# A change to a kernel

A Trainium2 kernel in raw Bass. Each change is traced through the code before it is run; then its result is given, and at the end why.

## The inputs

From the reference program:

~~~python
kernel_name = 'mk_seq_preln_d1_jaxref_r8_7ce3b1'
~~~

The reference program's inputs, by name, type and shape:

~~~text
L0_attn_x: float32 [4, 1024, 128]
L0_attn_Wqkv: float32 [128, 384]
L0_attn_Wout: float32 [128, 128]
L0_ffn_group_centroids: float32 [8, 128]
L0_ffn_expert_centroids: float32 [32, 128]
L0_ffn_bias: float32 [32]
L0_ffn_wg: float32 [32, 128, 256]
L0_ffn_wu: float32 [32, 128, 256]
L0_ffn_wd: float32 [32, 256, 128]
L0_ffn_sg: float32 [128, 256]
L0_ffn_su: float32 [128, 256]
L0_ffn_sd: float32 [256, 128]
~~~

## The kernel

This version passes the check below. Parts that the changes do not touch are left out, as marked.

~~~python
from collections import namedtuple
from contextlib import ExitStack
import concourse.bass as bass
from concourse import mybir
F32 = mybir.dt.float32
F32R = mybir.dt.float32r
BF16 = mybir.dt.bfloat16
U32 = mybir.dt.uint32
ALU = mybir.AluOpType
ACT = mybir.ActivationFunctionType
AX = mybir.AxisListType
P = 128
H, DH, WIN = 16, 8, 64
HALF = DH // 2
STRIP = 64
NS = P // STRIP
NG = H // NS
NPART = 6
Q_SLOTS = ((0, 1, 3), (3, 1, 2), (5, 1, 1))
K_SLOTS = ((1, 2, 3), (0, 4, 2), (2, 1, 1))
PEN_ROW = NPART * DH
PW = 2 * P
NX = 4
NU = PW // P * H // 4
NEG = -1e30
NE, NGR, TOPG, TOPK = 32, 8, 4, 4
EPG = NE // NGR
FF = 256
EPS = 1e-5
Tile = namedtuple("Tile", "n half b")
def tile_of(half, b):
    return Tile(2 * half + b, half, b)
def constants(N, T):
    import numpy as np
    cap = max(1, int(N / NE * TOPK * 1.25))
    p = np.arange(P)
    theta = (1.0 / np.float32(10000.0) ** (np.arange(HALF, dtype=np.float32) / np.float32(HALF))).astype(np.float32)
    dim = p // H
    freq = (np.arange(T).astype(np.float32)[None, :] * theta[dim % HALF][:, None]).astype(np.float32)
    sign = np.where(dim < HALF, -1.0, 1.0)[:, None]
    kb = np.arange(P)[None, :]
    head_rows = np.zeros((P, NG), np.float32)
    for s in range(NS):
        for part in range(2):
            head_rows[STRIP * s + part * NG:STRIP * s + (part + 1) * NG] = np.eye(NG)
    fields = {
        "ident": np.eye(P),
        "before": (p[:, None] < p[None, :]),
        "maskq": np.where((kb > p[:, None] % WIN) & (kb <= p[:, None] % WIN + WIN), 0.0, NEG),
        "eye2": (kb % WIN == p[:, None] % WIN),
        "head_rows": head_rows,
        "zero": np.zeros((P, 1)),
        "pen": np.where(p % STRIP == PEN_ROW, NEG, 0.0)[:, None],
        "numbers": np.tile(np.arange(NE), (P, 1)),
        "first": np.tile(np.arange(NE) * (cap // P), (P, 1)),
        "limit": np.tile((np.arange(NE) + 1) * cap, (P, 1)),
        "pair": ((p[:, None, None] * (N // P) + np.arange(N // P)[None, :, None]) * TOPK + np.arange(TOPK)).reshape(P, -1),
        "cos": np.cos(freq),
        "sin": np.sin(freq) * sign,
    }
    at, where = 0, {}
    for name, a in fields.items():
        where[name] = (at, a.shape[1])
        at += a.shape[1]
    return np.concatenate([np.asarray(a, np.float32) for a in fields.values()], 1), where, cap
def block_kernel(nc, x, w_qkv, w_out, group_c, expert_c, bias, w_g, w_u, w_d, s_g, s_u, s_d, const, out, where, cap):
    BT, T, D = x.shape
    N = BT * T
    NT = N // P
    NP = N // PW
    NSLOT = NE * cap
    ST = cap // P
    ROW = D + 2
    OOB = float(1 << 20)
    QK_SCALE = float(DH) ** -0.5
    CH = cap // 2
    TAB = where["cos"][0]
    NM = N // 512
    DRAIN = 3
    EARLY = 6
    NR = 16
    CSTEPS = 2
    SUMS = NT // 2
    PE_SUMS = tuple(range(2, SUMS, 3))
    DVE_SUMS = tuple(q for q in range(SUMS) if q not in PE_SUMS)
    GROUPS = ((0, 2), (2, 4), (4, 12), (12, 20), (20, 28), (28, 32))
    def group_of(n):
        return [g for g, (first, last) in enumerate(GROUPS) if first <= 2 * n < last][0]
    NB = 3
    NZERO = 32
    FILL_ROWS = (0, 64, P)
    NFILL = 16
    FIRST_FILLS = 0
    assert FILL_ROWS[1] * ST >= PW
    assert D == P and cap % P == 0 and NT % 2 == 0 and H * DH == D and T % PW == 0 and T // PW == NX
    x_v = x.rearrange("b (t p) d -> p (b t) d", p=P)
    out_v = out.rearrange("b (t p) d -> p (b t) d", p=P)
    slots_d = nc.dram_tensor("expert_slots", [NSLOT, ROW], F32, kind="Internal").ap()
    pairs_d = nc.dram_tensor("pair_results", [N * TOPK, D], F32, kind="Internal").ap()
    q_d = nc.dram_tensor("rotated_queries", [NP, NPART, DH, NS, NG * PW], BF16, kind="Internal").ap()
    k_d = nc.dram_tensor("rotated_keys", [NP, NPART, DH, NS, NG * (WIN + PW)], BF16, kind="Internal").ap()
    slots_v = slots_d.rearrange("(e p j) c -> e p (j c)", p=P, j=ST)
    pairs_v = pairs_d.rearrange("(p t k) d -> t p (k d)", p=P, k=TOPK)
    with ExitStack() as ctx:
        def sb(name, shape, dt=F32, stack=None):
            return (stack or ctx).enter_context(nc.sbuf_tensor(name, shape, dt))
        def sem(name):
            return ctx.enter_context(nc.semaphore(name))
        bank_pairs = [ctx.enter_context(nc.psum_tensor(f"banks{i}", [P, 2, 512], F32)) for i in range(4)]
        bank = [bank_pairs[i // 2][:, i % 2] for i in range(8)]
        x_all = sb("x_all", [P, NT, D])
        xT_all = sb("xT_all", [P, WIN + N])
        xfT_all = xT_all[:, WIN:WIN + N]
        cst = sb("cst", [P, TAB])
        def field(name):
            at, n = where[name]
            return cst[:, at:at + n]
        ident = field("ident")
        numbers = field("numbers")
        pair = field("pair")
        wqkv = sb("wqkv", [P, 3 * D])
        wp = sb("wp", [P, 2, D])
        wsw = sb("wsw", [P, 2, D])
        wout = sb("wout", [P, D])
        ident_b = sb("ident_b", [P, P], BF16)
        before_b = sb("before_b", [P, P], BF16)
        ones_b = sb("ones_b", [P, P], BF16)
        maskq_b = sb("maskq_b", [P, P], BF16)
        eye2_b = sb("eye2_b", [P, P], BF16)
        pick = sb("pick", [P, NG, P], BF16)
        mT = sb("mT", [P, PW], BF16)
        cent = sb("cent", [NGR + NE, D])
        cent_sq = sb("cent_sq", [NGR + NE, D])
        cent_n = sb("cent_n", [NGR + NE, 4])
        centT = sb("centT", [P, NGR + NE])
        bias_b = sb("bias_b", [P, NE])
        mhalf = sb("mhalf", [P, 8])
        powers = sb("powers", [P, 3, 2])
        st1 = sb("st1", [P, NT, 6])
        st2 = sb("st2", [P, 2, 6])
        mv1 = sb("mv1", [P, NT, 2])
        mv2 = sb("mv2", [P, 2, 2, 2])
        ve1 = sb("ve1", [P, NT])
        pn = sb("pn", [P, NT])
        off1 = sb("off1", [P, NT])
        pin = sb("pin", [P, 3, 2])
        pout = sb("pout", [P, 2, 3, 2])
        off2 = sb("off2", [P, 2])
        unit = sb("unit", [P, 2])
        xn = sb("xn", [P, 2, D])
        ta = sb("ta", [P, 2, PW])
        tb = sb("tb", [P, 2, PW])
        rr = sb("rr", [P, 2, PW])
        r1 = sb("r1", [P, 2, PW])
        parts = sb("parts", [P, 2, 3, 2, WIN + PW], BF16)
        tabs = sb("tabs", [P, 2, T])
        mx = sb("mx", [P, 2, NS, NG])
        mp = sb("mp", [P, 2, NS, STRIP], BF16)
        pvT = sb("pvT", [P, 2, 512])
        rec = sb("rec", [P, 2, H])
        on = sb("on", [P, 2, D])
        oT = sb("oT", [P, PW])
        xfe = sb("xfe", [P, NB, 2, TOPK, ROW])
# ... lines 164 to 206 left out
        zeroed cent_sum cent_len cent_unit centT_done centT_evac casts pick_cast fills swapped strip_fill strip_pen key_lead
        st1_done mv1_done ve1_ready n_pow off1_ready xn_ready xnT_done xnT_evac proj_done rope_c rope_s rope_sum split_hi split_rest split_mid split_lo
        qk_written v_done v_evac v_prev vals_zero p1_scores p1_reduced negm mT_done mT_evac
        p2_scores exp_done pv_done pv_evac pvT_done recip onorm oT_done oT_evac wout_done x1_ready ln2 powers_set w_pow off2_ready unit_ready xf_ready xf_copied
# ... lines 211 to 213 left out
        S = namedtuple("Semaphores", names)(*[sem(n) for n in names])
# ... lines 215 to 222 left out
        def wait(eng, s, value):
            if not (isinstance(value, int) and value < 1):
                eng.wait_ge(s, value)
        def hold(eng):
            eng.nop(nofuse=True)
        def attention_steps(step):
            for tau in range(-1, NP + 6):
                step(*[tau - k if 0 <= tau - k < NP else None for k in (-1, 0, 2, 3, 4, 5, 6)])
        def lagged_steps(eng, step, count, ahead):
            FIRST = 3
            LAST = FIRST + (count - 1 - FIRST) // 2 * 2
            lags = range(-1 if ahead else 0, 2)
            def straight(n):
                step(*[tile_of((n - k) // 2, (n - k) % 2) if 0 <= n - k < count else None for k in lags])
# ... lines 237 to 245 left out
        def _(sp):
# ... lines 247 to 253 left out
            def load_wgu(e, c):
                sp.dma_start(wgu[:, c, 0], w_g[e]).then_inc(wgu_arrived[c], 16)
                sp.dma_start(wgu[:, c, 1], w_u[e]).then_inc(wgu_arrived[c], 16)
            def load_wdn(e, c):
                sp.dma_start(wdn[:, c], w_d[e].rearrange("(h p) n -> p h n", p=P)).then_inc(wdn_arrived[c], 16)
            def load_slots(e, c):
                sp.dma_start(xg[:, c].rearrange("p j c -> p (j c)"), slots_v[e]).then_inc(xg_arrived[c], 16)
            def zero_pairs(i):
                per = NT // NZERO
                sp.dma_start(pairs_d.rearrange("(p t k) d -> p t (k d)", p=P, k=TOPK)[:, i * per:(i + 1) * per],
                             zero[:, :].unsqueeze(1).broadcast_to([P, per, TOPK * D])).then_inc(S.zeroed, 16)
            def fill_slots(piece):
                part, i = piece // NFILL, piece % NFILL
                per = NE // NFILL
                lo, hi = FILL_ROWS[part:part + 2]
                rows = slots_v[i * per:(i + 1) * per, lo:hi].rearrange("e (q r) c -> q e (r c)", r=2)
                sp.dma_start(rows, xg[0:(hi - lo) // 2, :, :, :].rearrange("p r j c -> p (r j c)").unsqueeze(1)
                             .broadcast_to([(hi - lo) // 2, per, 2 * ST * ROW])).then_inc(filled[part], 16)
            def write_part(m, a):
                for w, (to, (first, step, count), lead) in enumerate(((q_d, Q_SLOTS[a], WIN), (k_d, K_SLOTS[a], 0))):
                    if w and a == 0:
                        sp.wait_ge(S.key_lead, m + 1)
                    rows = to[m, first:first + step * (count - 1) + 1:step].rearrange("n d s (g t) -> (d s g) n t", g=NG)
                    sp.dma_start(rows, parts[:, m % 2, a, w, lead:].unsqueeze(1)
                                 .broadcast_to([P, count, WIN + PW - lead])).then_inc(S.qk_written, 16)
# ... lines 279 to 282 left out
            def next_piece():
                piece = next(pieces, None)
                if piece is None:
                    return
                if piece < 2 * NFILL:
                    fill_slots(piece)
                else:
                    if piece == 2 * NFILL:
                        sp.wait_ge(S.zero_done, 1)
                    zero_pairs(piece - 2 * NFILL)
            sp.wait_ge(S.strip_fill, 2)
            for m in range(NP):
                sp.wait_ge(S.split_hi, m + 1)
                write_part(m, 0)
                if m:
# ... lines 298 to 327 left out
            def reload(e, c):
                sp.wait_ge(S.xgT_done, 2 * (e - 1))
                sp.wait_ge(S.ypair_ready, e - 1)
                load_slots(e, c)
                sp.wait_ge(S.wgu_lo, e - 1)
                load_wgu(e, c)
            def reload_down(e, c):
                sp.wait_ge(S.y_evac, ST * (e - 1))
                load_wdn(e, c)
# ... lines 337 to 344 left out
            for b in range(2):
                sp.wait_ge(y_sent[b], 16 * ST * (NE // 2))
            sp.wait_ge(S.zeroed, 16 * NZERO)
            pairs_in = pairs_d.rearrange("(p t k) d -> p t (k d)", p=P, k=TOPK)
            def load_results(q):
                c = q % (NR // 2)
                sp.dma_start(results[c].rearrange("p t k d -> p (t k d)"),
                             pairs_in[:, 2 * q:2 * q + 2, :].rearrange("p t c -> p (t c)")).then_inc(r_arrived[c], 16)
            for q in range(NR // 2):
                load_results(q)
            for q in range(NR // 2, NT // 2):
                freed = q - NR // 2
                if freed in PE_SUMS:
                    sp.wait_ge(S.sum_done, PE_SUMS.index(freed) + 1)
                else:
                    sp.wait_ge(S.comb_step, CSTEPS * (DVE_SUMS.index(freed) + 1))
                load_results(q)
        @block.gpsimd
        def _(pool):
            g = nc.gpsimd
            g.memset(mhalf[:, :], -0.5).then_inc(S.cent_len, 1)
            g.memset(powers[:, 0], -0.5).then_inc(S.powers_set, 1)
            g.memset(powers[:, 1], 0.5).then_inc(S.powers_set, 1)
            g.memset(powers[:, 2], -0.5).then_inc(S.powers_set, 1)
            g.memset(xg[:, :, :, 0:D], 0.0).then_inc(S.fill_done, 1)
            g.memset(xg[:, :, :, D:D + 1], OOB).then_inc(S.fill_done, 1)
            g.memset(xg[:, :, :, D + 1:ROW], 0.0).then_inc(S.fill_done, 1)
            g.memset(qS[:, :, :, :].rearrange("p x g t -> p (x g t)").bitcast(F32), 1.0019378662109375).then_inc(S.strip_fill, 1)
            def first_power(group):
                first, last = GROUPS[group]
                pool.wait_ge(S.ve1_ready, group + 1)
                pool.wait_ge(S.cent_len, 1)
                g.tensor_tensor(pn[:, first:last], ve1[:, first:last], mhalf[:, 0:last - first], ALU.pow).then_inc(S.n_pow, 1)
            first_power(0)
            first_power(1)
            pool.wait_ge(S.cent_sum, 1)
            g.tensor_scalar(cent_n[:, 1:2], cent_n[:, 0:1], 1e-24, None, ALU.max).then_inc(S.cent_len, 1)
            pool.wait_ge(S.cent_len, 2)
            g.tensor_tensor(cent_n[:, 2:3], cent_n[:, 1:2], mhalf[0:NGR + NE, 0:1], ALU.pow).then_inc(S.cent_len, 1)
            g.memset(kS[:, :, :, :].rearrange("p x g t -> p (x g t)").bitcast(F32), 0.0).then_inc(S.strip_fill, 1)
            def step(n, f, p, s, w, r, z):
                y = z - 1 if z is not None and 0 < z and z - 1 + 4 < NP else None
                def dispatch(m, j, k):
                    g.indirect_dma_start(
                        out=slots_d, out_offset=bass.IndirectOffsetOnAxis(ap=sidx[:, m % NB, j, k:k + 1], axis=0),
                        in_=xfe[:, m % NB, j, k, :], in_offset=None, bounds_check=NSLOT - 1,
                        oob_is_err=False).then_inc(dispatched[m % NB], 16)
                def paced(maxima_done):
                    if p is not None:
                        pool.wait_ge(S.p1_reduced, NU * p + maxima_done)
                        hold(pool)
                if f is not None and f < 3:
                    first_power(f + 2)
                if f == 0:
                    g.memset(zero[:, :], 0.0).then_inc(S.zero_done, 1)
                    g.memset(xT_all[:, 0:WIN], 0.0).then_inc(S.fills, 1)
                    g.memset(mp[:, :, :, :], 0.0).then_inc(S.fills, 1)
                    g.memset(vals[:, :, :, :, :, :].rearrange("p x j b h c -> p (x j b h c)"), 0.0).then_inc(S.vals_zero, 1)
                    pool.wait_ge(S.vals_zero, 1)
                    g.memset(vals[:, :, :, :, :, DH:DH + 1], 1.0).then_inc(S.fills, 1)
                if f == 2:
                    first_power(5)
                def counted():
                    pool.wait_ge(S.sel_ready, r + 1)
                    if r == 0:
                        pool.wait_ge(S.casts, 6)
                    wait(pool, S.acc_ready, r)
                    m = marks[:, r % 2]
                    g.tensor_tensor(sum2[:, :], m[:, 1], m[:, 2], ALU.add).then_inc(S.marks_added, 1)
                    pool.wait_ge(S.marks_added, r + 1)
                    wait(pool, S.pos_done, r)
                    g.tensor_tensor(marks[:, 1 - r % 2, 0], m[:, 0], sum2[:, :], ALU.add).then_inc(S.acc_ready, 1)
                def ready(m):
                    if m < len(FILL_ROWS) - 1:
                        pool.wait_ge(filled[m], 16 * NFILL)
                    pool.wait_ge(S.xf_copied, m + 1)
                    pool.wait_ge(S.xf_ready, 2 * m + 2)
                    pool.wait_ge(S.gate_done, 2 * m + 2)
                    pool.wait_ge(S.slot_ready, m + 1)
                    hold(pool)
                def behind(signal, value):
                    pool.wait_ge(signal, value)
                    hold(pool)
                def lengths_raised():
                    pool.wait_ge(S.ln2, 6 * w + 6)
                    if w == 0:
                        pool.wait_ge(S.powers_set, 3)
                    wait(pool, S.xf_ready, 2 * (w - 1))
                    wait(pool, S.unit_ready, w - 1)
                    g.tensor_tensor(pout[:, w % 2], pin[:, :, :], powers[:, :, :], ALU.pow).then_inc(S.w_pow, 1)
                if p is None and z is not None:
                    if y is not None:
                        dispatch(y, 1, 0)
                        dispatch(y, 1, 1)
                        behind(S.exp_done, NU * s + 2)
                        dispatch(y, 1, 2)
                        dispatch(y, 1, 3)
                    ready(z)
                    dispatch(z, 0, 0)
                    if s is not None:
                        behind(S.exp_done, NU * s + 4)
                    elif w is not None:
                        behind(S.oT_evac, w + 1)
                    dispatch(z, 0, 1)
                    if w is not None:
                        behind(S.x1_ready, w + 1)
                    dispatch(z, 0, 2)
                    if w is not None:
                        lengths_raised()
                    elif r is not None:
                        behind(S.sc_ready, r + 1)
                    dispatch(z, 0, 3)
                    if s is not None:
                        behind(S.exp_done, NU * s + 6)
                    dispatch(z, 1, 0)
                    if s is not None:
                        behind(S.exp_done, NU * s + 8)
                    dispatch(z, 1, 1)
                    if r is not None:
                        counted()
                    for k in range(2, TOPK):
                        dispatch(z, 1, k)
                    return
                if y is not None:
                    behind(S.slot_ready, z + 1)
                    dispatch(y, 1, 0)
                    paced(4)
                    dispatch(y, 1, 1)
                    if f is not None:
                        behind(S.rope_sum, f + 1)
                    elif s is not None:
                        behind(S.exp_done, NU * s + 4)
                    dispatch(y, 1, 2)
                    paced(6)
                    dispatch(y, 1, 3)
                if z is not None:
                    ready(z)
                    if w is not None:
                        behind(S.x1_ready, w + 1)
                    dispatch(z, 0, 0)
                    if f is not None:
                        behind(S.split_mid, f + 1)
                    else:
                        behind(S.exp_done, NU * s + 6)
                    dispatch(z, 0, 1)
                if w is not None:
                    lengths_raised()
                if z is not None:
                    dispatch(z, 0, 2)
                if r is not None:
                    counted()
                if z is not None:
                    dispatch(z, 0, 3)
            attention_steps(step)
            pool.wait_ge(S.zeroed, 16 * NZERO)
            def scatter(e, c, more):
                pool.wait_ge(S.yidx_ready, e + 1)
                for j in range(ST):
                    if j == 3 and more:
                        pool.wait_ge(S.h_mul, 4 * e + 8)
                    pool.wait_ge(S.y_evac, ST * e + (j + 1))
                    hold(pool)
                    g.indirect_dma_start(
                        out=pairs_d, out_offset=bass.IndirectOffsetOnAxis(ap=yidx[:, c, j:j + 1], axis=0),
                        in_=yout[:, c, j, :], in_offset=None, bounds_check=N * TOPK - 1,
                        oob_is_err=False).then_inc(y_sent[c], 16)
            with pool.Fori(0, NE // 2 - 1) as i:
                for c in range(2):
                    scatter(2 * i + c, c, True)
            scatter(NE - 2, 0, True)
            scatter(NE - 1, 1, False)
        @block.scalar
        def _(act):
            a = nc.scalar
            act.dma_start(wqkv[:, :], w_qkv).then_inc(S.wqkv_loaded, 16)
            act.dma_start(cent[0:NGR, :], group_c).then_inc(S.cent_loaded, 16)
            act.dma_start(cent[NGR:NGR + NE, :], expert_c).then_inc(S.cent_loaded, 16)
            act.dma_start(wout[:, :], w_out).then_inc(S.attn_w_loaded, 16)
            act.dma_start(bias_b[:, :], bias.rearrange("(o e) -> o e", o=1).broadcast_to([P, NE]))\
               .then_inc(S.attn_w_loaded, 16)
            def shared_silu(m, halves=(0, 1)):
                for h in halves:
                    act.wait_ge(S.sh_gu, 4 * m + (2 * h + 1))
                    wait(act, S.sh_down, m - 1)
                    a.activation(sact[:, m % 2, h], bank[h][:, :], ACT.Silu).then_inc(S.sh_act, 1)
            def step(n, f, p, s, w, r, z):
                def exponentials(j, c):
                    if s is not None:
                        wait(act, S.pv_done, 2 * (s - 1) + (j + 1))
                        for st in range(NS):
                            u = 4 * j + NS * c + st
                            act.wait_ge(S.p2_scores, NU * s + (u + 1))
                            a.activation(pt[:, u], bank[2 + st][:, :], ACT.Exp, scale=QK_SCALE).then_inc(S.exp_done, 1)
                def values_out(m, j):
                    if m is not None:
                        act.wait_ge(S.pv_done, 2 * m + (j + 1))
                        wait(act, S.pvT_done, 2 * m - 1 + j)
                        a.copy(pvT[:, j], bank[6][:, :]).then_inc(S.pv_evac, 1)
                def turned_out():
                    act.wait_ge(S.xfT_done, r + 1)
                    a.copy(xfT_all[:, r * PW:(r + 1) * PW], bank[5][:, 0:PW]).then_inc(S.xfT_evac, 1)
                def middle():
                    if f is not None:
                        act.wait_ge(S.split_rest, f + 1)
                        a.copy(parts[:, f % 2, 1, :, WIN:], r1[:, :, :]).then_inc(S.split_mid, 1)
                def norm_out(m):
                    act.wait_ge(S.xnT_done, m + 1)
                    a.copy(xT_all[:, WIN + m * PW:WIN + (m + 1) * PW], bank[5][:, 0:PW]).then_inc(S.xnT_evac, 1)
                values_out(w, 1)
                if f is not None and f not in (1, 2):
                    norm_out(f)
                if n is not None:
                    act.wait_ge(S.off1_ready, group_of(n) + 1)
                    wait(act, S.xnT_done, n)
                    for t in (2 * n, 2 * n + 1):
                        a.activation(xn[:, t % 2], x_all[:, t, :], ACT.Identity, bias=off1[:, t:t + 1], scale=pn[:, t:t + 1])\
# ... lines 561 to 588 left out
                if f is not None:
# ... lines 590 to 598 left out
                    if f == 0:
# ... lines 600 to 602 left out
                        a.copy(centT[:, :], bank[0][:, 0:NGR + NE]).then_inc(S.centT_evac, 1)
                    act.wait_ge(S.rope_sum, f + 1)
                    wait(act, S.qk_written, 16 * 6 * (f - 1))
                    a.copy(parts[:, f % 2, 0, :, WIN:], rr[:, :, :]).then_inc(S.split_hi, 1)
                if f == 0 or f == 1:
                    norm_out(f + 1)
# ... lines 609 to 617 left out
                values_out(s, 0)
                if r is not None and w != NP - 1:
                    turned_out()
                if w == NP - 1:
# ... lines 622 to 652 left out
                def silu(ch):
                    for h in range(2):
                        act.wait_ge(S.gu_done, 8 * e.n + (4 * ch + 2 * h + 1))
                        a.activation(hact[:, e.b, h, ch * CH:(ch + 1) * CH], bank[2 + h][:, 0:CH], ACT.Silu)\
                         .then_inc(S.h_act, 1)
# ... lines 658 to 689 left out
        def _(pe):
# ... lines 691 to 693 left out
            def shared_gate_up(m, halves=(0, 1)):
                if m == 0 and 0 in halves:
                    pe.wait_ge(S.w_loaded, 16 * 3)
                    pe.wait_ge(S.p1_reduced, NU * NP)
# ... lines 698 to 706 left out
            def shared_down(m):
                pe.wait_ge(S.sh_mul, 2 * m + 2)
                if m == 0:
                    pe.wait_ge(S.onorm, NP)
                if m == 1:
                    pe.wait_ge(S.x1_ready, NP)
                wait(pe, S.sh_added, m - 1)
                for j in range(4):
                    for h in range(2):
                        last = mm(bank[6 + m % 2][:, j * D:(j + 1) * D], sact[:, m % 2, h, j * P:(j + 1) * P], sdw[:, h, :],
                                  start=(h == 0), stop=(h == 1))
                last.then_inc(S.sh_down, 1)
            def step(n, f, p, s, w, r, z):
# ... lines 720 to 746 left out
                def second_scores(j, c):
# ... lines 748 to 765 left out
                    for i in range(4):
                        for hb in range(2):
                            for st in range(NS):
                                rows = slice(STRIP * st, STRIP * (st + 1))
                                at = j * P + hb * WIN
                                last = mm(bank[2 + st][:, i * P + hb * WIN:i * P + (hb + 1) * WIN],
                                          kS[rows, s % NX, 4 * c + i, at:at + P],
                                          qS[rows, s % NX, 4 * c + i, at:at + WIN], start=False,
                                          stop=(i == 3 and hb == 1), skip_group_check=True)
                                if i == 3 and hb == 1:
                                    last.then_inc(S.p2_scores, 1)
                def weighted_values(m, j, c):
# ... lines 778 to 793 left out
                def norm_turned():
                    pe.wait_ge(S.xn_ready, 2 * f + 2)
                    if z is not None:
                        pe.wait_ge(S.sc_ready, z + 1)
                    wait(pe, S.rope_s, f)
                    for j in range(2):
                        last = nc.tensor.transpose(bank[5][:, j * P:(j + 1) * P], xn[:, j], ident)
                    last.then_inc(S.xnT_done, 1)
                def projection_swapped():
                    pe.wait_ge(S.xnT_evac, f + 1)
                    if f == 0:
                        pe.wait_ge(S.swapped, 6)
                    for c in range(2):
                        last = mm(bank[5][:, c * PW:(c + 1) * PW], wsw[:, c], xT_all[:, WIN + f * PW:WIN + (f + 1) * PW],
                                  start=True, stop=True)
                    last.then_inc(S.proj_done, 1)
                def projection():
                    if z is not None:
                        pe.wait_ge(S.pos_read, z + 1)
                    if s is not None:
                        pe.wait_ge(S.v_evac, 3 * s + 3)
                    wait(pe, S.rope_c, f)
                    for c in range(2):
                        last = mm(bank[4][:, c * PW:(c + 1) * PW], wp[:, c], xT_all[:, WIN + f * PW:WIN + (f + 1) * PW],
# ... lines 818 to 823 left out
                def tokens_turned():
                    pe.wait_ge(S.xf_ready, 2 * r + 2)
                    if f is not None:
                        pe.wait_ge(S.rope_s, f + 1)
                    if z is not None:
                        pe.wait_ge(S.sc_ready, z + 1)
                    for j in range(2):
                        last = nc.tensor.transpose(bank[5][:, j * P:(j + 1) * P], xfe[:, r % NB, j, 0, 0:D], ident)
                    last.then_inc(S.xfT_done, 1)
                def routed():
                    pe.wait_ge(S.xfT_evac, r + 1)
                    for j in range(2):
                        at = PW + j * (NGR + NE)
                        last = mm(bank[5][:, at:at + NGR + NE], xfT_all[:, r * PW + j * P:r * PW + (j + 1) * P],
                                  centT[:, :], start=True, stop=True)
                    last.then_inc(S.router_done, 1)
                if f is not None and s is None:
                    norm_turned()
                    projection_swapped()
# ... lines 843 to 845 left out
                if w is not None:
                    weighted_values(w, 1, 1)
                if f is not None and s is not None:
                    norm_turned()
                if s is not None:
# ... lines 851 to 875 left out
                if r == NP - 1:
                    shared_down(0)
                    shared_gate_up(1, (1,))
                if f is not None and s is not None:
                    projection_swapped()
                if p is not None:
                    first_scores(0, 1)
                if f is not None and s is not None:
                    projection()
                if s is not None:
# ... lines 886 to 914 left out
                if p is not None:
                    if f is not None:
                        pe.wait_ge(S.rope_c, f + 1)
                    if z is not None:
                        pe.wait_ge(S.pos_read, z + 1)
# ... lines 920 to 925 left out
                if p is not None:
                    first_scores(1, 1)
                if r is not None and w != NP - 1:
                    routed()
                if r == NP - 1:
# ... lines 931 to 954 left out
                def gate_up(ch):
                    for h in range(2):
                        for w in range(2):
                            wait(pe, (S.h_act, S.h_mul)[w],
                                 4 * e.n + (2 * ch + h - 1) if not isinstance(e.n, int) or e.n else 2 * ch + h - 1)
                            for wp, xp in ((0, 0), (0, 1), (1, 0)):
                                last = mm(bank[2 + 2 * w + h][:, 0:CH],
                                          wgu_parts[:, e.b, wp, w, h * P:(h + 1) * P],
                                          xgT_parts[:, e.b, xp, ch * CH:(ch + 1) * CH],
                                          start=(wp + xp == 0), stop=(wp == 1))
                            last.then_inc(S.gu_done, 1)
# ... lines 966 to 1010 left out
        def _(dve):
            v = nc.vector
            v.memset(ones_b[:, :], 1.0).then_inc(S.casts, 1)
            def statistics(first, last):
                for t in range(first, last):
                    v.bn_stats(st1[:, t], x_all[:, t, :]).then_inc(S.st1_done, 1)
                for t in range(first, last):
                    dve.wait_ge(S.st1_done, t + 1)
                    hold(dve)
                    v.bn_aggr(mv1[:, t], st1[:, t]).then_inc(S.mv1_done, 1)
            def variances(group):
                first, last = GROUPS[group]
                dve.wait_ge(S.mv1_done, last)
                var = mv1[:, first:last, 1]
                v.scalar_tensor_tensor(ve1[:, first:last], var, EPS, var, ALU.add, ALU.max).then_inc(S.ve1_ready, 1)
            def offsets(group):
                first, last = GROUPS[group]
                dve.wait_ge(S.n_pow, group + 1)
                v.scalar_tensor_tensor(off1[:, first:last], mv1[:, first:last, 0], -1.0, pn[:, first:last], ALU.mult, ALU.mult)\
                 .then_inc(S.off1_ready, 1)
            dve.wait_ge(S.x_first, 16)
            statistics(*GROUPS[0])
            variances(0)
            dve.wait_ge(S.wqkv_loaded, 16)
            for w in range(2):
                given = wqkv[:, w * D:(w + 1) * D].rearrange("p (g s c i) -> p c i s g", s=NS, c=2, i=HALF)
                into = wsw[:, w].rearrange("p (c i s g) -> p c i s g", c=2, i=HALF, s=NS)
                for c in range(2):
                    v.tensor_copy(into[:, c], given[:, 1 - c]).then_inc(S.swapped, 1)
                v.tensor_copy(wp[:, w].rearrange("p (d s g) -> p d s g", s=NS, g=NG),
                              wqkv[:, w * D:(w + 1) * D].rearrange("p (g s d) -> p d s g", s=NS, d=DH))\
                 .then_inc(S.swapped, 1)
            offsets(0)
            statistics(*GROUPS[1])
            variances(1)
            dve.wait_ge(S.const_loaded, 16)
            for copy in (v.tensor_copy(ident_b[:, :], ident),
                         v.tensor_copy(before_b[:, :], field("before")),
                         v.tensor_copy(maskq_b[:, :], field("maskq")),
                         v.tensor_copy(eye2_b[:, :], field("eye2")),
                         v.tensor_copy(marks[:, 0, 0], field("first"))):
                copy.then_inc(S.casts, 1)
            offsets(1)
            def shared_product(m, halves=(0, 1)):
                for h in halves:
                    dve.wait_ge(S.sh_act, 2 * m + (h + 1))
                    dve.wait_ge(S.sh_gu, 4 * m + (2 * h + 2))
                    v.tensor_tensor(sact[:, m % 2, h], sact[:, m % 2, h], bank[2 + h][:, :], ALU.mult).then_inc(S.sh_mul, 1)
            def shared_add(m):
                dve.wait_ge(S.sh_down, m + 1)
                xs = x_all[:, 4 * m:4 * m + 4, :]
                v.tensor_tensor(xs, xs, bank[6 + m % 2][:, :].rearrange("p (t d) -> p t d", d=D), ALU.add)\
                 .then_inc(S.sh_added, 1)
            def step(n, f, p, s, w, r, z):
                row = lambda t: x_all[:, t, :]
                by_group = lambda ap: ap.rearrange("p j (g e) -> p j g e", g=NGR)
                by_head = lambda bk: bk[:, :].rearrange("p (h d) -> p h d", h=H)
                def maxima(j, c):
                    dve.wait_ge(S.p1_scores, NU * p + 4 * j + NS * (c + 1))
                    v.tensor_reduce(mx[:, j, :, 4 * c:4 * c + 4], bank_pairs[0][:, :, :].rearrange("p s (c j) -> p s c j", c=4),
                                    AX.X, ALU.max).then_inc(S.p1_reduced, NS)
                top = mx[:, :, :, :].rearrange("p j s g -> p (j s) g")
                minus_part = lambda part: mp[:, :, :, part * NG:(part + 1) * NG].rearrange("p j s g -> p (j s) g")
                def minus():
                    dve.wait_ge(S.p1_reduced, NU * (p + 1))
                    wait(dve, S.mT_done, p)
                    if p == 0:
                        dve.wait_ge(S.fills, 3)
                    v.tensor_scalar(minus_part(0), top, -1.0, None, ALU.mult).then_inc(S.negm, 1)
                    dve.wait_ge(S.negm, 2 * p + 1)
                    v.scalar_tensor_tensor(minus_part(1), top, -1.0, minus_part(0), ALU.mult,
                                           ALU.subtract).then_inc(S.negm, 1)
                def rotate():
                    at = f % NX * PW
                    if f == 0:
                        dve.wait_ge(S.x_next, 16)
                    if f == 1:
                        dve.wait_ge(S.x_loaded, 16)
                    group = GROUPS[f + 2] if f < 2 else None
                    if f == 0:
                        statistics(group[0], group[0] + 5)
                    if f == 0:
                        dve.wait_ge(S.tab_loaded, 16)
                    for q, (t, bk, done) in ((1, (tb, bank[5], S.rope_s)), (0, (ta, bank[4], S.rope_c))):
                        dve.wait_ge(S.proj_done, 2 * f + 2 - q)
                        v.tensor_tensor(t[:, :, :], bk[:, :].rearrange("p (c t) -> p c t", c=2),
                                        tabs[:, q:q + 1, at:at + PW].broadcast_to([P, 2, PW]), ALU.mult).then_inc(done, 1)
                        if group and q:
                            begin = group[0] + (5 if f == 0 else 0)
                            statistics(begin, begin + 2)
                    dve.wait_ge(S.rope_c, f + 1)
                    dve.wait_ge(S.rope_s, f + 1)
                    wait(dve, S.split_hi, f)
                    v.tensor_tensor(rr[:, :, :], ta[:, :, :], tb[:, :, :], ALU.add).then_inc(S.rope_sum, 1)
                    if f == 0:
                        statistics(group[0] + 7, group[1])
                        variances(2)
                    if f == 1:
                        statistics(group[0] + 2, group[0] + 5)
                def rest():
                    dve.wait_ge(S.split_hi, f + 1)
                    wait(dve, S.split_mid, f)
                    v.tensor_tensor(r1[:, :, :], rr[:, :, :], parts[:, f % 2, 0, :, WIN:], ALU.subtract).then_inc(S.split_rest, 1)
                    if f == 1:
                        statistics(GROUPS[3][0] + 5, GROUPS[3][1])
                def low():
                    dve.wait_ge(S.split_mid, f + 1)
                    wait(dve, S.qk_written, 16 * 6 * (f - 1))
                    v.tensor_tensor(parts[:, f % 2, 2, :, WIN:], r1[:, :, :], parts[:, f % 2, 1, :, WIN:], ALU.subtract).then_inc(S.split_lo, 1)
                def normalise():
                    sums = bank_pairs[3][:, :, :].rearrange("p j (h d) -> p j h d", h=H)
                    dve.wait_ge(S.pvT_done, 2 * w + 2)
                    v.reciprocal(rec[:, :, :], sums[:, :, :, DH]).then_inc(S.recip, 1)
                    wait(dve, S.oT_done, w)
                    dve.wait_ge(S.recip, w + 1)
                    v.tensor_tensor(on[:, :, :].rearrange("p j (h d) -> p j h d", h=H), sums[:, :, :, 0:DH],
                                    rec[:, :, :].unsqueeze(3).broadcast_to([P, 2, H, DH]), ALU.mult).then_inc(S.onorm, 1)
                def add_attention():
                    dve.wait_ge(S.wout_done, w + 1)
                    xs = x_all[:, 2 * w:2 * w + 2, :]
                    v.tensor_tensor(xs, xs, bank[7][:, PW:2 * PW].rearrange("p (j d) -> p j d", j=2), ALU.add)\
                     .then_inc(S.x1_ready, 1)
                def second_stats():
                    dve.wait_ge(S.x1_ready, w + 1)
                    for j in range(2):
                        hold(dve)
                        v.bn_stats(st2[:, j], row(2 * w + j)).then_inc(S.ln2, 1)
                    for j in range(2):
                        dve.wait_ge(S.ln2, 6 * w + 1 + j)
                        hold(dve)
                        v.bn_aggr(mv2[:, w % 2, j], st2[:, j]).then_inc(S.ln2, 1)
                def lengths():
                    var = mv2[:, w % 2, :, 1]
                    dve.wait_ge(S.ln2, 6 * w + 4)
                    wait(dve, S.w_pow, w)
                    v.tensor_scalar(pin[:, 0:2], var.unsqueeze(1).broadcast_to([P, 2, 2]), EPS, None, ALU.add).then_inc(S.ln2, 1)
                    v.tensor_scalar(pin[:, 2], var, float(D), 1e-24 * EPS, ALU.mult, ALU.max).then_inc(S.ln2, 1)
                def second_norm():
                    dve.wait_ge(S.w_pow, r + 1)
                    wait(dve, S.xf_ready, 2 * r)
                    v.scalar_tensor_tensor(off2[:, :], mv2[:, r % 2, :, 0], -1.0, pout[:, r % 2, 0], ALU.mult, ALU.mult)\
                     .then_inc(S.off2_ready, 1)
                    v.tensor_tensor(unit[:, :], pout[:, r % 2, 1], pout[:, r % 2, 2], ALU.mult).then_inc(S.unit_ready, 1)
                def scores():
                    dve.wait_ge(S.router_done, r + 1)
                    dve.wait_ge(S.unit_ready, r + 1)
                    v.tensor_tensor(sc[:, :, :], bank[5][:, PW:PW + 2 * (NGR + NE)].rearrange("p (j e) -> p j e", j=2),
                                    unit[:, :].unsqueeze(2).broadcast_to([P, 2, NGR + NE]), ALU.mult)\
                     .then_inc(S.sc_ready, 1)
                    dve.wait_ge(S.sc_ready, r + 1)
                    if r == 0:
                        dve.wait_ge(S.attn_w_loaded, 16 * 2)
                    v.tensor_tensor(es[:, :, :], sc[:, :, NGR:NGR + NE],
                                    bias_b[:, :].unsqueeze(1).broadcast_to([P, 2, NE]), ALU.add).then_inc(S.route, 1)
                def groups():
                    for j in range(2):
                        hold(dve)
                        v.max(gm8[:, j], sc[:, j, 0:NGR]).then_inc(S.route, 1)
                    for j in range(2):
                        dve.wait_ge(S.route, 16 * r + 2 + j)
                        hold(dve)
                        v.max_index(gi8[:, j], gm8[:, j], sc[:, j, 0:NGR]).then_inc(S.route, 1)
                    dve.wait_ge(S.route, 16 * r + 5)
                    v.tensor_tensor(geq[:, :, :, :],
                                    numbers[:, 0:NGR].unsqueeze(1).unsqueeze(3).broadcast_to([P, 2, NGR, TOPG]),
                                    gi8[:, :, 0:TOPG].unsqueeze(2).broadcast_to([P, 2, NGR, TOPG]), ALU.is_equal)\
                     .then_inc(S.route, 1)
                    dve.wait_ge(S.route, 16 * r + 6)
                    v.tensor_reduce(gsel[:, :, :], geq[:, :, :, :], AX.X, ALU.add).then_inc(S.route, 1)
                def masked():
                    dve.wait_ge(S.route, 16 * r + 7)
                    v.tensor_scalar(gpen[:, :, :], gsel[:, :, :], 1e9, -1e9, ALU.mult, ALU.add).then_inc(S.route, 1)
                    v.tensor_tensor(by_group(es2[:, :, :]), by_group(es[:, :, :]),
                                    gsel[:, :, :].unsqueeze(3).broadcast_to([P, 2, NGR, EPG]), ALU.mult)\
                     .then_inc(S.route, 1)
                    dve.wait_ge(S.route, 16 * r + 9)
                    v.tensor_tensor(by_group(es[:, :, :]), by_group(es2[:, :, :]),
                                    gpen[:, :, :].unsqueeze(3).broadcast_to([P, 2, NGR, EPG]), ALU.add)\
                     .then_inc(S.route, 1)
                def experts():
                    dve.wait_ge(S.route, 16 * r + 10)
                    for j in range(2):
                        hold(dve)
                        v.max(em8[:, j], es[:, j]).then_inc(S.route, 1)
                    for j in range(2):
                        dve.wait_ge(S.route, 16 * r + 11 + j)
                        hold(dve)
                        v.max_index(ei8[:, j], em8[:, j], es[:, j]).then_inc(S.route, 1)
                    wait(dve, S.gate_exp, 2 * r)
                    v.tensor_tensor(ed4[:, :, :], em8[:, :, 0:TOPK], em8[:, :, 0:1].broadcast_to([P, 2, TOPK]),
                                    ALU.subtract).then_inc(S.route, 1)
                def mark():
                    dve.wait_ge(S.route, 16 * r + 14)
                    v.tensor_tensor(oh[:, :, :, :], numbers.unsqueeze(1).unsqueeze(1).broadcast_to([P, 2, TOPK, NE]),
                                    ei8[:, :, 0:TOPK].unsqueeze(3).broadcast_to([P, 2, TOPK, NE]), ALU.is_equal)\
                     .then_inc(S.route, 1)
                    dve.wait_ge(S.route, 16 * r + 16)
                    wait(dve, S.pos_done, r - 1)
                    wait(dve, S.acc_ready, r - 1)
                    with nc.allow_low_precision("zeros and ones"):
                        v.tensor_reduce(marks[:, r % 2, 1:3], oh[:, :, :, :].rearrange("p j k e -> p j e k"), AX.X,
                                        ALU.add).then_inc(S.sel_ready, 1)
                def places():
                    dve.wait_ge(S.pos_done, z + 1)
                    both = bank[4][:, 0:2 * NE].rearrange("p (j e) -> p j e", j=2)
                    v.tensor_tensor(over[:, :, :], both, field("limit").unsqueeze(1).broadcast_to([P, 2, NE]), ALU.is_ge)\
                     .then_inc(S.slots, 1)
                    dve.wait_ge(S.slots, 2 * z + 1)
                    v.scalar_tensor_tensor(place[:, :, :], over[:, :, :], OOB, both, ALU.mult, ALU.add)\
                     .then_inc(S.pos_read, 1)
                def chosen():
                    dve.wait_ge(S.pos_read, z + 1)
                    v.tensor_tensor(ohp[:, :, :, :], oh[:, :, :, :],
                                    place[:, :, :].unsqueeze(2).broadcast_to([P, 2, TOPK, NE]), ALU.mult).then_inc(S.slots, 1)
                    dve.wait_ge(S.slots, 2 * z + 2)
                    wait(dve, dispatched[z % NB], 16 * 2 * TOPK * (z // NB))
                    with nc.allow_low_precision("one whole number and zeros"):
                        v.tensor_reduce(sidx[:, z % NB], ohp[:, :, :, :], AX.X, ALU.add).then_inc(S.slot_ready, 1)
                def gates():
                    dve.wait_ge(S.gate_exp, 2 * z + 2)
                    v.reciprocal(exr[:, :], exs[:, :]).then_inc(S.gate_done, 1)
                    dve.wait_ge(S.gate_done, 2 * z + 1)
                    v.tensor_tensor(xfe[:, z % NB, :, :, D + 1], ex4[:, :, :],
                                    exr[:, :].unsqueeze(2).broadcast_to([P, 2, TOPK]), ALU.mult).then_inc(S.gate_done, 1)
                def at(m, operation, *args):
                    if m is not None:
                        operation(*args)
# ... lines 1238 to 1303 left out
            def combine(i, q):
# ... lines 1305 to 1308 left out
                two = results[c]
                v.tensor_tensor(two[:, :, 0:2], two[:, :, 0:2], two[:, :, 2:TOPK], ALU.add).then_inc(S.half_sum, 1)
                xp = x_all[:, 2 * q:2 * q + 2, :]
                for k in range(2):
                    dve.wait_ge(S.half_sum, i + 1)
                    if k:
                        dve.wait_ge(S.comb_step, CSTEPS * i + 1)
                    v.tensor_tensor(xp, xp, two[:, :, k], ALU.add).then_inc(S.comb_step, 1)
            def expert_step(en, e, ed):
                def times_up(ch):
                    for h in range(2):
                        dve.wait_ge(S.h_act, 4 * e.n + (2 * ch + h + 1))
                        dve.wait_ge(S.gu_done, 8 * e.n + (4 * ch + 2 * h + 2))
                        hs = hact[:, e.b, h, ch * CH:(ch + 1) * CH]
                        v.tensor_tensor(hs, hs, bank[4 + h][:, 0:CH], ALU.mult).then_inc(S.h_mul, 1)
# ... lines 1324 to 1359 left out
_INS = ["L0_attn_x", "L0_attn_Wqkv", "L0_attn_Wout", "L0_ffn_group_centroids", "L0_ffn_expert_centroids",
        "L0_ffn_bias", "L0_ffn_wg", "L0_ffn_wu", "L0_ffn_wd", "L0_ffn_sg", "L0_ffn_su", "L0_ffn_sd"]
def kernel(**inputs):
# ... lines 1363 to 1368 left out
    for name in _INS:
        a = _np.ascontiguousarray(inputs[name])
        arrays[f"in_{name}_dram"] = a
        args.append(nc.dram_tensor(f"in_{name}_dram", a.shape, _mybir.dt.from_np(a.dtype), kind="ExternalInput").ap())
# ... lines 1373 to 1375 left out
    args.append(nc.dram_tensor("constants_dram", const.shape, _mybir.dt.float32, kind="ExternalInput").ap())
    args.append(nc.dram_tensor("out_0_dram", shape, _mybir.dt.float32, kind="ExternalOutput").ap())
# ... lines 1378 to 1381 left out
~~~

## The check

Each version is built for the chip and then run in the instruction-level simulator with its race detector on. The run must end, and the outputs must be finite and agree with the reference within bounds. A version can fail by a data race, a semaphore race, a deadlock, NaN or inf, wrong values, a read of memory that it has not written, or a refusal by the build. The simulator fills memory that was never written with NaN and refuses most reads of bytes that still belong to an earlier tile. The race detector takes semaphore waits and drains, with what follows from them, as order. Queue order serves between TensorE's matmuls and transposes, except in the row-tile case below; on another engine it does not order a compute instruction's write after an earlier compute instruction's read, whatever the distance. It also counts as data races, when nothing orders them, two engines on one PSUM bank and 32-partition quadrant, reads included; two matmuls from different row tiles of one tiling mode into one bank and quadrant; and two Pool instructions in which different Q7 cores both read or both write the same 16 partitions, the cores being counted from each operand's start partition. A wait on an engine's compute instruction covers its earlier compute instructions. Most reads of SBUF or PSUM bytes last written under another tensor's name are refused, padding included.

## Change 1, to the kernel above

~~~diff
--- before.py
+++ after.py
@@ -80,6 +80,7 @@
     EARLY = 6
     NR = 16
     CSTEPS = 2
+    ROPE_POOL = 3
     SUMS = NT // 2
     PE_SUMS = tuple(range(2, SUMS, 3))
     DVE_SUMS = tuple(q for q in range(SUMS) if q not in PE_SUMS)
@@ -422,6 +423,12 @@
                     pool.wait_ge(S.gate_done, 2 * m + 2)
                     pool.wait_ge(S.slot_ready, m + 1)
                     hold(pool)
+                def rotated():
+                    pool.wait_ge(S.rope_c, f + 1)
+                    pool.wait_ge(S.rope_s, f + 1)
+                    wait(pool, S.split_hi, f)
+                    wait(pool, S.split_rest, f)
+                    g.tensor_tensor(rr[:, :, :], ta[:, :, :], tb[:, :, :], ALU.add).then_inc(S.rope_sum, 1)
                 def behind(signal, value):
                     pool.wait_ge(signal, value)
                     hold(pool)
@@ -471,12 +478,14 @@
                     paced(4)
                     dispatch(y, 1, 1)
                     if f is not None:
-                        behind(S.rope_sum, f + 1)
+                        rotated()
                     elif s is not None:
                         behind(S.exp_done, NU * s + 4)
                     dispatch(y, 1, 2)
                     paced(6)
                     dispatch(y, 1, 3)
+                if y is None and f is not None and f >= ROPE_POOL:
+                    rotated()
                 if z is not None:
                     ready(z)
                     if w is not None:
@@ -1093,15 +1102,17 @@
                         dve.wait_ge(S.tab_loaded, 16)
                     for q, (t, bk, done) in ((1, (tb, bank[5], S.rope_s)), (0, (ta, bank[4], S.rope_c))):
                         dve.wait_ge(S.proj_done, 2 * f + 2 - q)
+                        wait(dve, S.rope_sum, f)
                         v.tensor_tensor(t[:, :, :], bk[:, :].rearrange("p (c t) -> p c t", c=2),
                                         tabs[:, q:q + 1, at:at + PW].broadcast_to([P, 2, PW]), ALU.mult).then_inc(done, 1)
                         if group and q:
                             begin = group[0] + (5 if f == 0 else 0)
                             statistics(begin, begin + 2)
-                    dve.wait_ge(S.rope_c, f + 1)
-                    dve.wait_ge(S.rope_s, f + 1)
-                    wait(dve, S.split_hi, f)
-                    v.tensor_tensor(rr[:, :, :], ta[:, :, :], tb[:, :, :], ALU.add).then_inc(S.rope_sum, 1)
+                    if f < ROPE_POOL:
+                        dve.wait_ge(S.rope_c, f + 1)
+                        dve.wait_ge(S.rope_s, f + 1)
+                        wait(dve, S.split_hi, f)
+                        v.tensor_tensor(rr[:, :, :], ta[:, :, :], tb[:, :, :], ALU.add).then_inc(S.rope_sum, 1)
                     if f == 0:
                         statistics(group[0] + 7, group[1])
                         variances(2)
~~~

### Trace

1. The diff, in its order.
   - `ROPE_POOL = 3` adds a constant.
   - Pool gains `rotated()`. It waits on `rope_c`, `rope_s`, `split_hi` and `split_rest`, reads `ta` and `tb`, writes `rr` and increments `rope_sum`.
   - In the `y` branch, `behind(S.rope_sum, f + 1)` becomes `rotated()`.
   - A second call stands under `y is None and f is not None and f >= ROPE_POOL`.
   - DVE `rotate()` gains `wait(dve, S.rope_sum, f)` before each product into `tb` and `ta`.
   - The DVE sum and its three waits now stand under `f < ROPE_POOL`.

2. Sizes. `GROUPS` ends at 32, so NT=32, N=4096, NP=16. `NX = 4` gives T=1024, and NU = 2*16/4 = 8. `attention_steps` gives n=tau+1, f=tau, p=tau-2, s=tau-3, w=tau-4, r=tau-5, z=tau-6. `y` is z-1 for z=1..12.

3. Is each sum made exactly once?
   - f=0,1,2: `y` is None and f<3, so Pool makes none and DVE makes it.
   - f=3,4,5: z is None, so `y` is None, and the second call runs.
   - f=6: z=0, `0 < z` is false, and the second call runs.
   - f=7: z=1, y=0, and the first call runs. f=15: z=9, y=8, the first call again.
   - The early-return branch needs p None with z present, which is tau>=18, where f is None.
   - Sixteen increments result, three from DVE and thirteen from Pool, with none missing or doubled.

4. Can increments of `rope_sum` from two engines meet one wait in either order? The fourth increment, Pool's first, follows `pool.wait_ge(S.rope_c, 4)`. The DVE product behind that count ran after `wait(dve, S.rope_sum, 3)`, which needs all three DVE increments. Later increments all come from Pool, each again behind its own `rope_c`. A wait for 3 therefore takes only the DVE increments, and the change of hands is ordered.

5. Operand legality. `ta`, `tb` and `rr` are SBUF tensors `[P, 2, PW]` of fp32 by the default of `sb`, and `tensor_tensor` add runs on GpSimd. No PSUM operand is present; the bank reads stay in the DVE products. All three start at partition 0 with 128 partitions, so core k reads and writes only its own 16. The neighbouring Pool compute instructions also start at partition 0, so no core crosses into another core's partitions.

6. Reads of `ta` and `tb`. At f=3 Pool waits for `rope_c` 4 and `rope_s` 4, the counts of exactly the two products of f=3. Overwriting at f=4: DVE writes `tb` then `ta`, each after `wait(dve, S.rope_sum, 4)`, which is Pool's completion for f=3. At f=15 the wait is for 15, made by `rotated` at f=14. Both directions are ordered.

7. Overwriting `rr`. Its printed readers are ACT's copy into `parts[..., 0]`, counted by `split_hi`, and DVE's `rest()`, counted by `split_rest`. At f=3 Pool waits for 3 of each, which are the readers of f=2. DVE's write at f=2 lies before `rope_c` 4. The same counts hold at f=7 and f=15.

8. Readers of the new `rr`. ACT waits `act.wait_ge(S.rope_sum, f + 1)`, now Pool's completion. DVE `rest()` waits `split_hi` f+1, whose ACT copy follows that wait, so Pool's write reaches DVE through ACT. No direct wait is needed.

9. Waits gone from DVE at f>=3. `rope_c`, `rope_s` and `split_hi` also ordered later DVE work after earlier DVE work. Which later writes might have leaned on them?
   - `r1`: `rest()` overwrites what `low()` of f-1 read. `split_hi` f+1 follows `rope_sum` f+1, then Pool, then `rope_c` f+1 on DVE, which covers the `low()` of the previous step. ACT's reader of `r1` is covered by `wait(dve, S.split_mid, f)`.
   - `parts[..., 2]`: `low()` waits `qk_written` itself.
   - `unit`: its reader in `scores()` is followed at once by `sc_ready` r+1. `es` and `sc`: the `route` waits.
   - `oh`: read by `chosen()`, then `slots` 2z+2.
   - `st2`, `mv2`: `x1_ready` w+1 and the `ln2` waits.
   - `ohp`: the following `chosen()` waits `pos_read`, which is a later DVE completion.
   - `mx`: overwritten by `maxima` of p+1 after `minus` of p read it. Both printed functions wait on PE-side counts, and the middle of the PE's `first_scores` is left out, as is the order in the DVE `step`. The old rope wait could matter only if it stood between these two; Pool's old pacing (`paced(4)`, rope sum, `paced(6)`) puts it between maxima of one p instead. That is suggestive, not proof.

10. Deadlock at f=3..6. At f=3 Pool has only `first_power(5)` of f=2 behind it. At f=4 `rotated()` stands before `lengths_raised()`, and at f=5 before `counted()` with r=0. Before f=5, Pool must finish `lengths_raised` for w=0, which needs `ln2` 6 from DVE step 4. That DVE step needs `rope_sum` 5 at most, which Pool gave earlier in its own step 4. At f=6 the sum precedes `ready(0)`, so `split_mid` 7, awaited later in that step, is reachable.

11. Deadlock at f=7. Pool first needs `slot_ready` 2 and, by `paced(4)`, `p1_reduced` 8*5+4 = 44, the first two maxima of p=5. Could these now hang on `rope_sum` 8?
   - On the PE, `first_scores(0, 1)` is called before `projection()`. The old DVE sum needed the result of `projection()`, and ACT waited for that sum. So those scores cannot depend on ACT work behind its `rope_sum` wait, or the old kernel would have stopped too. `projection()` also waits `pos_read` z+1, so `places(z)` precedes `rope_c`.
   - On DVE, the danger is `rest()` (behind `split_hi` 8) placed before `chosen(1)` or before the second maxima. That would close a cycle: Pool on DVE, DVE on ACT, ACT on Pool. The order is in the left-out part of DVE `step`, so it cannot be settled from print. Pool's old sequence, slot, four maxima, rope sum, six maxima, indicates that both come first.

12. The next step's DVE product. At f=8 it waits for `rope_sum` 8 from Pool step 7. What Pool needs there comes from DVE step 7 or earlier, and `rotated`'s own `split_hi` 7 and `split_rest` 7 come from step 6. The trailing `counted()` of step 7 needs the `mark()` of the same DVE step. No wait reaches forward into a later step.

13. The wait and nop removed from the `y` branch. The following `dispatch(y, 1, 2)` reads `xfe` and `sidx` of y, already covered by `ready(y)` in the previous Pool step. The old wait only paced the queue, so no data depended on it.

14. Weighing. The arithmetic is the same fp32 sum, the counts agree at the first, middle and last trips, and both directions on `ta`, `tb` and `rr` are closed. The riskiest new access is Pool's write of `rr` against `rest()` on DVE, closed by `wait(pool, S.split_rest, f)`. The remaining doubt is a cycle through the unseen DVE order at f>=7, then a same-engine overwrite that leaned on the dropped DVE waits. The forecast is that the version will pass.

Verdict before the run: it passes the check (chance of passing: 83 in 100).

### Result

The version passed the check. It also gave the right result on a Trainium2 chip.

## Why change 1 passed

A near version deadlocked:

~~~text
DeadlockException: Deadlock detected!
simulate(): machine quiescent with 25 timeline(s) still parked — deadlock:
  Core 0: DVE waits for ACT, ACT waits for PL, PL waits for DVE.
  The program has branches, so an instruction said to be still to come may never run.
  Core 0: DVE is stuck at I-8589 (EventSemaphore, just before kernel.py:1118): split_hi (Sem136) is 1 and must be >= 2. ACT I-1561 (TensorCopy, kernel.py:614) would add 1, but ACT is stuck at it; 14 more instructions would add to it.
  Core 0: ACT is stuck at I-1561 (TensorCopy, kernel.py:614): rope
~~~

From that version to this one:

~~~diff
--- before.py
+++ after.py
@@ -81,4 +81,5 @@
     NR = 16
     CSTEPS = 2
+    ROPE_POOL = 3
     SUMS = NT // 2
     PE_SUMS = tuple(range(2, SUMS, 3))
@@ -484,5 +485,5 @@
                     paced(6)
                     dispatch(y, 1, 3)
-                if y is None and f is not None:
+                if y is None and f is not None and f >= ROPE_POOL:
                     rotated()
                 if z is not None:
@@ -1108,4 +1109,9 @@
                             begin = group[0] + (5 if f == 0 else 0)
                             statistics(begin, begin + 2)
+                    if f < ROPE_POOL:
+                        dve.wait_ge(S.rope_c, f + 1)
+                        dve.wait_ge(S.rope_s, f + 1)
+                        wait(dve, S.split_hi, f)
+                        v.tensor_tensor(rr[:, :, :], ta[:, :, :], tb[:, :, :], ALU.add).then_inc(S.rope_sum, 1)
                     if f == 0:
                         statistics(group[0] + 7, group[1])
~~~

The easiest place to break was the first trips, where Pool also supplies the LayerNorm powers. With f=1, Pool's step opens with `if f is not None and f < 3: first_power(f + 2)`, and `first_power(3)` waits for `ve1_ready` 4. That count comes from `variances(3)`, which waits for `mv1_done` 20. The statistics of tiles 17 to 19 sit in DVE `rest()` at f=1, behind `dve.wait_ge(S.split_hi, f + 1)`, so behind `split_hi` 2. ACT makes `split_hi` 2 only after `rope_sum` 2.

The near version had Pool make `rope_sum` 2 in `rotated()`, later in the same Pool step. The message fits: `split_hi (Sem136) is 1 and must be >= 2`, ACT parked on `rope…`, "PL waits for DVE". It is cut before naming Pool's wait, but the printed code forces it to be `ve1_ready` 4.

In this version `f >= ROPE_POOL` and `if f < ROPE_POOL` leave the sums of f=0, 1, 2 on DVE, the three steps in which Pool calls `first_power`. In those steps ACT's wait for `rope_sum` needs no Pool sum, and from f=3 no `first_power` call remains. The deciding rule comes from the code: an in-order queue must not place a wait ahead of the instruction on which that wait depends.

The trace in hindsight. The forecast was right, but the trace never tested why the bound is 3. Step 3 counted three DVE sums and thirteen Pool sums correctly without connecting them to `first_power`.

Step 10 is false where it says "Pool has only `first_power(5)` of f=2 behind it": `first_power(4)` is also issued in that step. Its deadlock search began at f=3, after the trips that the constant protects.

Steps 4, 6 and 7 close the count and buffer orders. Step 9 (the `r1` order and `mx`) and step 11 (DVE order at f=7) leaned on left-out lines; step 11 also argued from the old pacing. The pass settles both doubts for the simulator: no cycle, no race reported. The near version stopped at f=1, so its f=2 was never reached.

To carry over. When work on an engine's critical path moves to another in-order queue, list the waits already ahead of it there for each early trip, and follow each back to see whether its producer needs the moved result. A guard constant such as `ROPE_POOL` should be checked against the trips that carry those waits.
